# Finer hand-offs in the sorted-expert and recurrence phase: layer-norm moments by part, recurrence input matmul in quarters, Vector work reordered

A Trainium2 kernel in raw Bass, reviewed for correctness before it was run.

## The reference

~~~python
import numpy as np
import jax
import jax.numpy as jnp
def _softmax(x, axis=-1):
    return jax.nn.softmax(x, axis=axis)
def _gelu(x):
    return jax.nn.gelu(x, approximate=True)
def _silu(x):
    return jax.nn.silu(x)
def _sigmoid(x):
    return jax.nn.sigmoid(x)
def _layernorm(x, axis=-1, eps=1e-05):
    m = jnp.mean(x, axis=axis, keepdims=True)
    v = jnp.var(x, axis=axis, keepdims=True)
    return (x - m) / jnp.sqrt(v + eps)
def _scatter_add(tgt, idx, src, axis=0):
    return tgt.at[idx].add(src)
def _segment_sum(src, seg, n):
    return jax.ops.segment_sum(src, seg, n)
kernel_name = 'mk_hybrid_d1_jaxref_r8_7ec2b7'
def setup_inputs(seed: int=0):
    np.random.seed(seed)
    _w = jnp.asarray
    def _L0_attn_a_setup():
        import jax, jax.numpy as jnp
        import numpy as np
        N_SCALES = 11
        D4 = [0.4829629131445341, 0.8365163037378079, 0.2241438680420134, -0.1294095225512604]
        B, N, D, H = (4, 256, 128, 16)
        HD = D // H
        def _shift(t, offset):
            return jnp.pad(t, ((0, 0), (0, 0), (offset, 0), (0, 0)))[:, :, :t.shape[2], :]
        key = jax.random.key(seed)
        ks = jax.random.split(key, 10)
        s = 0.02
        return {'x': jax.random.normal(ks[0], (B, N, D), jnp.float32), 'W_qkv': jax.random.normal(ks[1], (3 * D, D), jnp.float32) * s, 'b_qkv': jnp.zeros((3 * D,), jnp.float32), 'W_out': jax.random.normal(ks[2], (D, D), jnp.float32) * s, 'b_out': jnp.zeros((D,), jnp.float32), 'W_gate': jax.random.normal(ks[3], (D, D), jnp.float32) * s, 'b_gate': jnp.full((D,), 2.0, jnp.float32), 'scale_gain': jnp.zeros((N_SCALES, H), jnp.float32), 'W_qscale': jax.random.normal(ks[4], (N_SCALES, HD), jnp.float32) * 0.01, 'identity_bypass': jnp.full((H,), -4.0, jnp.float32)}
    _L0_attn_a_in = _L0_attn_a_setup()
    def _L0_attn_b_setup():
        import jax, jax.numpy as jnp
        import numpy as np
        LN_EPS = 1e-05
        key = jax.random.key(seed)
        ks = jax.random.split(key, 4)
        B_, S, D = (32, 128, 128)
        return {'x': jax.random.normal(ks[0], (B_, S, D), dtype=jnp.float32), 'A': jax.random.normal(ks[1], (D, D), dtype=jnp.float32) * 0.01, 'B': jax.random.normal(ks[2], (D, D), dtype=jnp.float32) * 0.01, 'C': jax.random.normal(ks[3], (D, D), dtype=jnp.float32) * 0.01, 'gamma': jnp.ones((D,), dtype=jnp.float32), 'beta': jnp.zeros((D,), dtype=jnp.float32)}
    _L0_attn_b_in = _L0_attn_b_setup()
    def _L0_ffn_setup():
        import jax, jax.numpy as jnp
        import numpy as np
        DIM, HIDDEN, E = (128, 512, 8)
        B, L = (2, 256)
        key = jax.random.key(seed)
        ks = jax.random.split(key, 6)
        s_in = 1.0 / np.sqrt(DIM)
        s_h = 1.0 / np.sqrt(HIDDEN)
        return {'x': jax.random.normal(ks[0], (B, L, DIM), dtype=jnp.float32), 'Wg': jax.random.uniform(ks[1], (E, DIM), jnp.float32, -s_in, s_in), 'W1': jax.random.uniform(ks[2], (E, DIM, HIDDEN), jnp.float32, -s_in, s_in), 'b1': jax.random.uniform(ks[3], (E, HIDDEN), jnp.float32, -s_in, s_in), 'W2': jax.random.uniform(ks[4], (E, HIDDEN, DIM), jnp.float32, -s_h, s_h), 'b2': jax.random.uniform(ks[5], (E, DIM), jnp.float32, -s_h, s_h)}
    _L0_ffn_in = _L0_ffn_setup()
    _d = {'L0_attn_a_x': _L0_attn_a_in['x'], 'L0_attn_a_W_qkv': _L0_attn_a_in['W_qkv'], 'L0_attn_a_b_qkv': _L0_attn_a_in['b_qkv'], 'L0_attn_a_W_out': _L0_attn_a_in['W_out'], 'L0_attn_a_b_out': _L0_attn_a_in['b_out'], 'L0_attn_a_W_gate': _L0_attn_a_in['W_gate'], 'L0_attn_a_b_gate': _L0_attn_a_in['b_gate'], 'L0_attn_a_scale_gain': _L0_attn_a_in['scale_gain'], 'L0_attn_a_W_qscale': _L0_attn_a_in['W_qscale'], 'L0_attn_a_identity_bypass': _L0_attn_a_in['identity_bypass'], 'L0_attn_b_A': _L0_attn_b_in['A'], 'L0_attn_b_B': _L0_attn_b_in['B'], 'L0_attn_b_C': _L0_attn_b_in['C'], 'L0_attn_b_gamma': _L0_attn_b_in['gamma'], 'L0_attn_b_beta': _L0_attn_b_in['beta'], 'L0_ffn_Wg': _L0_ffn_in['Wg'], 'L0_ffn_W1': _L0_ffn_in['W1'], 'L0_ffn_b1': _L0_ffn_in['b1'], 'L0_ffn_W2': _L0_ffn_in['W2'], 'L0_ffn_b2': _L0_ffn_in['b2']}
    _x0 = _d['L0_attn_a_x']
    _d['L0_attn_a_x'] = jax.random.normal(jax.random.fold_in(jax.random.key(seed), 1), (16, 512, 128), dtype=_x0.dtype)
    del _x0
    return _d
def reference(L0_attn_a_x, L0_attn_a_W_qkv, L0_attn_a_b_qkv, L0_attn_a_W_out, L0_attn_a_b_out, L0_attn_a_W_gate, L0_attn_a_b_gate, L0_attn_a_scale_gain, L0_attn_a_W_qscale, L0_attn_a_identity_bypass, L0_attn_b_A, L0_attn_b_B, L0_attn_b_C, L0_attn_b_gamma, L0_attn_b_beta, L0_ffn_Wg, L0_ffn_W1, L0_ffn_b1, L0_ffn_W2, L0_ffn_b2):
    def _L0_attn_a_ref(x, W_qkv, b_qkv, W_out, b_out, W_gate, b_gate, scale_gain, W_qscale, identity_bypass):
        import jax, jax.numpy as jnp
        import numpy as np
        N_SCALES = 11
        D4 = [0.4829629131445341, 0.8365163037378079, 0.2241438680420134, -0.1294095225512604]
        B, N, D, H = (4, 256, 128, 16)
        HD = D // H
        def _shift(t, offset):
            return jnp.pad(t, ((0, 0), (0, 0), (offset, 0), (0, 0)))[:, :, :t.shape[2], :]
        Bx, Nx, Dx = x.shape
        qkv = x @ W_qkv.T + b_qkv
        q, k, v = jnp.split(qkv, 3, axis=-1)
        q = q.reshape(Bx, Nx, H, HD).transpose(0, 2, 1, 3)
        k = k.reshape(Bx, Nx, H, HD).transpose(0, 2, 1, 3)
        v = v.reshape(Bx, Nx, H, HD).transpose(0, 2, 1, 3)
        q_offset = jnp.einsum('bhnd,sd->bhns', q, W_qscale)
        prior = scale_gain.T[None, :, None, :]
        gains = jax.nn.softmax(q_offset + prior, axis=-1)
        out = jnp.zeros_like(q)
        for j in range(N_SCALES):
            d = 1 << j
            g_j = gains[:, :, :, j:j + 1]
            for tau, h_coef in enumerate(D4):
                offset = d * tau
                if offset >= Nx:
                    continue
                k_s = k if offset == 0 else _shift(k, offset)
                v_s = v if offset == 0 else _shift(v, offset)
                qk = jnp.sum(q * k_s, axis=-1, keepdims=True)
                out = out + g_j * h_coef * qk * v_s
        bypass = jax.nn.softplus(identity_bypass)[None, :, None, None]
        local_qk = jnp.sum(q * k, axis=-1, keepdims=True)
        out = out + bypass * local_qk * v
        gathered = out.transpose(0, 2, 1, 3).reshape(Bx, Nx, Dx)
        gate = jax.nn.sigmoid(x @ W_gate.T + b_gate)
        return gathered * gate @ W_out.T + b_out
    def _L0_attn_b_ref(x, A, B, C, gamma, beta):
        import jax, jax.numpy as jnp
        import numpy as np
        LN_EPS = 1e-05
        batch, seq_len, d = x.shape
        xb = jnp.einsum('bsd,ed->sbe', x, B)
        def step(h, xb_t):
            h = jnp.tanh(h @ A.T + xb_t)
            y = h @ C.T
            return (h, y)
        h0 = jnp.zeros((batch, d), dtype=x.dtype)
        _, ys = jax.lax.scan(step, h0, xb)
        out = jnp.transpose(ys, (1, 0, 2)) + x
        mu = jnp.mean(out, axis=-1, keepdims=True)
        var = jnp.mean(jnp.square(out - mu), axis=-1, keepdims=True)
        return (out - mu) * jax.lax.rsqrt(var + LN_EPS) * gamma + beta
    def _L0_ffn_ref(x, Wg, W1, b1, W2, b2):
        import jax, jax.numpy as jnp
        import numpy as np
        DIM, HIDDEN, E = (128, 512, 8)
        B, L = (2, 256)
        gate_logits = jnp.einsum('bld,ed->ble', x, Wg)
        top1 = jnp.argmax(gate_logits, axis=-1)
        out = jnp.zeros_like(x)
        for e in range(E):
            mask = (top1 == e)[..., None]
            h = jax.nn.gelu(jnp.einsum('bld,dh->blh', x, W1[e]) + b1[e], approximate=False)
            y = jnp.einsum('blh,hd->bld', h, W2[e]) + b2[e]
            out = jnp.where(mask, y, out)
        return out
    x = L0_attn_a_x
    x = x + _L0_attn_a_ref(_layernorm(x, axis=-1), L0_attn_a_W_qkv, L0_attn_a_b_qkv, L0_attn_a_W_out, L0_attn_a_b_out, L0_attn_a_W_gate, L0_attn_a_b_gate, L0_attn_a_scale_gain, L0_attn_a_W_qscale, L0_attn_a_identity_bypass)
    x = x + _L0_ffn_ref(_layernorm(x, axis=-1), L0_ffn_Wg, L0_ffn_W1, L0_ffn_b1, L0_ffn_W2, L0_ffn_b2)
    x = x + _L0_attn_b_ref(_layernorm(x, axis=-1), L0_attn_b_A, L0_attn_b_B, L0_attn_b_C, L0_attn_b_gamma, L0_attn_b_beta)
    x = x + _L0_ffn_ref(_layernorm(x, axis=-1), L0_ffn_Wg, L0_ffn_W1, L0_ffn_b1, L0_ffn_W2, L0_ffn_b2)
    return x
_drawn_inputs = setup_inputs
def setup_inputs(seed=0):
    import zlib
    import numpy as np
    out = dict(_drawn_inputs(seed))
    spreads = {'L0_attn_a_b_qkv': (0.0, 0.443),
     'L0_attn_a_b_out': (0.0, 0.1),
     'L0_attn_a_b_gate': (2.0, 0.6),
     'L0_attn_a_scale_gain': (0.0, 0.8),
     'L0_attn_a_identity_bypass': (-4.0, 0.6),
     'L0_attn_b_gamma': (1.0, 0.2),
     'L0_attn_b_beta': (0.0, 0.1)}
    factors = {'L0_attn_a_W_qkv': 3.324,
     'L0_attn_a_W_out': 3.277,
     'L0_attn_a_W_gate': 8.0,
     'L0_attn_a_W_qscale': 8.0,
     'L0_attn_b_A': 8.0,
     'L0_attn_b_B': 4.987,
     'L0_attn_b_C': 5.377}
    for name, (base, spread) in spreads.items():
        noise = np.random.default_rng([zlib.crc32(name.encode()), seed]).standard_normal(out[name].shape)
        drawn = base * np.exp(spread * noise) if base else spread * noise
        out[name] = jnp.asarray(drawn.astype(out[name].dtype))
    for name, factor in factors.items():
        out[name] = (out[name] * factor).astype(out[name].dtype)
    return out
~~~

## The kernel before

This version passed the check below.

Parts that the change does not touch are left out, as marked.

~~~python
from collections import namedtuple
from contextlib import ExitStack
import numpy as np
import concourse.bass as bass
from concourse import mybir
F32 = mybir.dt.float32
F32R = mybir.dt.float32r
I32 = mybir.dt.int32
ACT = mybir.ActivationFunctionType
ALU = mybir.AluOpType
X_AXIS = mybir.AxisListType.X
ds = bass.ds
P = 128
NB, NT, D, H, NS, NE, NH = 16, 512, 128, 16, 11, 8, 512
HD = D // H
TILES = NB * NT // P
TT = P // NB
CT = 32
CW = CT * NB
TPC = CW // P
CHUNKS = NT // CT
Job = namedtuple("Job", "first chunks tiles slots")
def job(first, chunks):
    tiles = chunks * CW // P
    return Job(first, chunks, tiles, -(-(tiles + NE - 1) // PACK) * PACK)
PACK = 8
assert NE == 8
JOB = [job(0, 4), job(4, 4), job(8, 4), job(12, 4)] + [job(0, 4), job(4, 4), job(8, 4), job(12, 2), job(14, 2)]
JOBS, PASS1 = len(JOB), 4
CHUNKS_BEFORE = [sum(x.chunks for x in JOB[:n]) for n in range(JOBS + 1)]
TILES_BEFORE = [sum(x.tiles for x in JOB[:n]) for n in range(JOBS + 1)]
SLOTS_BEFORE = [sum(x.slots for x in JOB[:n]) for n in range(JOBS + 1)]
GT, ST = max(x.tiles for x in JOB), max(x.slots for x in JOB)
GC = GT * P // CW
HC = NH // P
RING = 8
EPS = 1e-5
D4 = [0.4829629131445341, 0.8365163037378079, 0.2241438680420134, -0.1294095225512604]
POW = [1 << m for m in range(9)]
TRI = [3 << m for m in range(8)]
PAD = 96 * NB
C_ID, C_UP, C_BLK, C_SEL = 0, 128, 256, 384
C_HM = C_SEL + 64
C_REV = C_HM + H
C_KT = C_REV + NE
C_SI = C_KT + GT
C_PW = C_SI + ST
C_KEPT = C_PW + ST
C_ESEL = C_KEPT
C_ALL = C_ESEL + 8 * P
# ... lines 51 to 72 left out
        self.base, self.n = 0, total
    def done(self, ins):
        ins.then_inc(self.sem, 1)
        self.n += 1
    def wait(self):
        self.eng.wait_ge(self.sem, self.base + self.n)
def active(i):
    last = CT * (i + 1) - 1
    g0 = [m for m in range(8) if POW[m] <= last]
    g1 = [m for m in range(8) if TRI[m] <= last]
    return g0, g1, POW[8] <= last
def products_of(i):
    g0, g1, g2 = active(i)
    return 1 + len(g0) + len(g1) + int(g2)
def pool_products(i):
    return min(4, len(active(i)[1]) - 1) + int(active(i)[2])
RANGES = [(1, 2), (2, 3), (3, 4), (4, 6), (6, 8), (8, 12), (12, CHUNKS - 1)]
for _lo, _hi in RANGES:
    assert all(active(x) == active(_lo) for x in range(_lo, _hi))
POOL_BEFORE = [sum(pool_products(x) for x in range(i)) for i in range(CHUNKS + 1)]
PRODUCTS_BEFORE = [sum(products_of(x) for x in range(i)) for i in range(CHUNKS + 1)]
def chunk_of(slot, h):
    return None if slot.pair is None else 2 * slot.pair + h
Slot = namedtuple("Slot", "tiles prep gather pair")
SLOTS = [
    Slot(None, 0, None, None),
    Slot(0, 1, None, None),
    Slot(1, 2, None, 0),
    Slot(2, 3, 1, 1),
    Slot(3, 4, 2, 2),
    Slot(4, None, 3, 3),
    Slot(None, 5, 4, 4),
    Slot(5, None, None, 5),
    Slot(None, 6, 5, 6),
    Slot(6, 7, None, 7),
    Slot(7, 8, 6, None),
    Slot(8, None, 7, None),
]
PREP_STEPS = [16 + 3 * q for q in range(GC)]
LEAD = 6
def pieces_after(n, h, k):
    lead = LEAD if h == 0 else 0
    if k < lead:
        return []
# ... lines 117 to 119 left out
def build(nc, a, consts, out):
    with ExitStack() as ctx:
        def sb(name, shape, dt=F32):
            return ctx.enter_context(nc.sbuf_tensor(name, shape, dt))
        def sem(name):
            return ctx.enter_context(nc.semaphore(name))
        xs = [nc.dram_tensor(f"sorted_x{f}", (ST * P, D), F32, kind="Internal").ap() for f in range(2)]
        ys = [nc.dram_tensor(f"sorted_y{f}", (ST * P, D), F32, kind="Internal").ap() for f in range(2)]
        X = sb("X", [P, TILES * D])
        XN = sb("XN", [P, TILES * D])
# ... lines 130 to 135 left out
        outT = sb("outT", [P, D])
        abcT = sb("abcT", [P, 3 * D])
        qkvb = sb("qkvb", [P, 4])
        halfgb = sb("halfgb", [P, 1])
# ... lines 140 to 147 left out
        nums = sb("nums", [P, 4])
        raw = sb("raw", [P, TILES * 6])
        mean = sb("mean", [P, TILES])
        rstd = sb("rstd", [P, TILES])
        raw2 = sb("raw2", [P, TPC * 6])
        mean2 = sb("mean2", [P, TPC])
# ... lines 154 to 165 left out
        K = sb("K", [P, PAD + NB * NT])
        V = sb("V", [P, PAD + NB * NT])
# ... lines 168 to 173 left out
        NPROD, NTERM = 5, 6
# ... lines 175 to 190 left out
        def in_k(n):
            if kat[0] < PAD + NB * NT < kat[0] + n:
                kat[0] = PAD + NB * NT
            kat[0] += n
            end = kat[0] % (PAD + NB * NT)
            return (K if kat[0] <= PAD + NB * NT else V)[:, end - n:end]
        w1b = [in_k(NH) for _ in range(RING)]
        xsb = [in_k(P) for _ in range(RING)]
# ... lines 199 to 212 left out
        bank = [ctx.enter_context(nc.psum_tensor(f"bank{j}", [P, 512], F32)) for j in range(8)]
# ... lines 214 to 222 left out
        S = {n: sem(n) for n in names}
# ... lines 224 to 262 left out
        def _(sp):
# ... lines 264 to 308 left out
            def store_output(n):
                sp.wait_ge(S["f_added"], n + 1)
                first = JOB[n].first * TPC
                with sp.Fori(first, first + JOB[n].tiles) as t:
                    sp.dma_start(x_dram(out, t), X[:, ds(t * D, D)]).then_inc(S["out_stored"], 16)
            for n in range(JOBS):
                if n >= PASS1 + 2:
                    store_output(n - 2)
                tiles(n)
# ... lines 318 to 321 left out
        def _(pool):
            step = Steps(pool, S["pool_step"])
            for k, x in enumerate((-0.5, 0.5, 1.0 / D, EPS)):
                last = nc.gpsimd.memset(nums[:, k:k + 1], x)
            step.done(last)
            step.wait()
            def moments(r, mu, rs, n):
                def op(dst, x, y, o):
                    return nc.gpsimd.tensor_tensor(dst, x, y, o)
# ... lines 331 to 348 left out
            MOMENTS = 4
            def statistics_of(r):
                pool.wait_ge(S["stats"], (r + 1) * GC)
                ts = slice(r * GT, (r + 1) * GT)
                moments(raw[:, r * GT * 6:(r + 1) * GT * 6], mean[:, ts], rstd[:, ts], GT).then_inc(S["rstd"], 1)
            def chunk(i, kind, nxt):
                n, base, adds = products_of(kind), before(i, kind), spread_before(i, kind)
                pool.wait_ge(S["q_ready"], i + 1)
                pool.wait_ge(S["kv_ready"], i * 2 + 2)
                if later(i):
                    pool.wait_ge(S["products_used"], base)
                for j in range(pool_products(kind)):
                    shift = shifts_of(kind)[n - pool_products(kind) + j]
                    nc.gpsimd.tensor_tensor(pool_prod[j], qT, sl(K, i * CW + (PAD - NB * shift), CW),
                                            ALU.mult).then_inc(S["pool_products"], 1)
                if later(i):
                    pool.wait_ge(S["gated"], i)
                for j in range(1, n):
                    pool.wait_ge(S["terms_ready"], base + (j + 1))
                    if j > 1:
                        pool.wait_ge(S["terms_added"], adds + (j - 1))
                    nc.gpsimd.tensor_tensor(acc, acc if j > 1 else term[0], term[j % NTERM],
                                            ALU.add).then_inc(S["terms_added"], 1)
            statistics_of(0)
            chunk(0, 0, 1)
            for lo, hi in RANGES:
                if lo < CHUNKS // GC:
                    statistics_of(lo)
                with pool.Fori(lo, hi) as i:
                    chunk(i, lo, i + 1)
            chunk(CHUNKS - 1, CHUNKS - 1, None)
            def scatter(n):
                pool.wait_ge(S["f_xn"], CHUNKS_BEFORE[n + 1])
                pool.wait_ge(S["f_slots_ready"], 2 * n + 1)
                if n < 2:
                    pool.wait_ge(S["zeros_written"], 16 * 2 * ((ST + 3) // 4))
                else:
                    pool.wait_ge(S["f_hidden"], SLOTS_BEFORE[n - 1])
                for t in range(JOB[n].tiles):
                    g = JOB[n].first * TPC + t
                    at = TILES_BEFORE[n] + t
                    nc.gpsimd.indirect_dma_start(
                        out=xs[n % 2], out_offset=bass.IndirectOffsetOnAxis(ap=slot_i[:, at:at + 1], axis=0),
                        in_=XN[:, g * D:(g + 1) * D], in_offset=None).then_inc(S["f_scattered"], 16)
            def gather(n):
                pool.wait_ge(S["f_scattered"], 16 * TILES_BEFORE[n + 1])
                for u in range(2):
                    pool.wait_ge(ys_out[u], 16 * SLOTS_BEFORE[n + 1] // 2)
                for t in range(JOB[n].tiles):
                    g = JOB[n].first * TPC + t
                    at = TILES_BEFORE[n] + t
                    nc.gpsimd.indirect_dma_start(
                        out=XN[:, g * D:(g + 1) * D], out_offset=None, in_=ys[n % 2],
                        in_offset=bass.IndirectOffsetOnAxis(ap=slot_i[:, at:at + 1], axis=0),
                    ).then_inc(S["f_gathered"], 16)
            def moments_in(c):
                pool.wait_ge(S["r_stats"], c + 1)
                moments(raw3[:], mean3[:], rstd3[:], TPC).then_inc(S["r_rstd"], 1)
            def moments_out(c):
                pool.wait_ge(S["r_stats2"], c + 1)
                moments(raw2[:], mean2[:], rstd2[:], TPC).then_inc(S["r_rstd2"], 1)
            def recurrence_moments(c):
                if c is not None:
                    if c + 1 < CHUNKS:
                        moments_in(c + 1)
                    if c > 0:
                        moments_out(c - 1)
            for slot in SLOTS:
                if slot.pair == 0:
                    gather(0)
                    moments_in(0)
                recurrence_moments(chunk_of(slot, 0))
                if slot.prep == JOBS - 1:
                    moments_out(CHUNKS - 1)
                if slot.prep is not None:
                    pool.wait_ge(S["f_stats"], CHUNKS_BEFORE[slot.prep + 1])
                    w = JOB[slot.prep].tiles
                    moments(raw[:, 0:6 * w], mean[:, 0:w], rstd[:, 0:w], w).then_inc(S["f_rstd"], 1)
                if slot.gather is not None:
                    gather(slot.gather)
                recurrence_moments(chunk_of(slot, 1))
                if slot.prep is not None:
                    scatter(slot.prep)
            gather(JOBS - 1)
        @block.scalar
        def _(act):
            def load(dst, src):
                act.dma_start(dst, src).then_inc(S["weights_in"], 16)
            for j in range(3):
                load(wload[:, j * D:(j + 1) * D], a["W_qkv"][j * D:(j + 1) * D, :])
            for j, n in enumerate(["W_gate", "W_out", "A", "B", "C"]):
                load(wload[:, (3 + j) * D:(4 + j) * D], a[n])
            load(small[0:NE, 0:D], a["Wg"])
            load(small[0:32, P:2 * P], a["b1"].rearrange("e (c p) -> (e c) p", p=P))
            with nc.allow_non_contiguous_dma(reason="a few small vectors become columns"):
                load(qkvb[:, 0:3], a["b_qkv"].rearrange("(a p) -> p a", p=P))
                load(qkvb[:, 3:4], a["b_gate"].rearrange("(p a) -> p a", a=1))
                load(byp[:, 0:1], bass.AP(a["identity_bypass"].tensor, 0, [[1, H], [0, HD], [1, 1]]))
                load(srows.rearrange("s (h i) -> s h i", i=HD),
# ... lines 448 to 516 left out
            def tokens_out(n, q):
                m = CHUNKS_BEFORE[n] + q
                act.wait_ge(S["f_xT_psum"], m + 1)
                act.wait_ge(S["f_lT_psum"], m)
                nc.scalar.activation(xnT[:], bank[1][:], ACT.Copy).then_inc(S["f_xT"], 1)
            def logits_out(n):
                act.wait_ge(S["f_lT_psum"], CHUNKS_BEFORE[n + 1])
                act.wait_ge(S["f_lg_psum"], n)
                h = 32 * JOB[n].chunks
                nc.scalar.activation(lT[0:h, :], bank[4][0:h, :], ACT.Copy).then_inc(S["f_lT"], 1)
            def turned(n, s):
# ... lines 528 to 569 left out
        def _(pe):
# ... lines 571 to 585 left out
            def keys_values(n, j):
                if j == 0:
                    pe.wait_ge(S["xT_ready"], n + 1)
                nc.tensor.matmul(bank[2 + j][:], projT[:, (1 + j) * D:(2 + j) * D], xnT[:],
                                 start=True, stop=True).then_inc(S["kv_psum"], 1)
            def queries(n):
                nc.tensor.matmul(bank[1][:], projT[:, 0:D], xnT[:], start=True, stop=True).then_inc(S["q_psum"], 1)
            def logits(n):
                pe.wait_ge(S["q_ready"], n + 1)
# ... lines 595 to 600 left out
                last.then_inc(S["logits"], 1)
            def weight_rows(n, first, end):
                pe.wait_ge(S["weights_ready"], n + 1)
                for c in range(first, end):
# ... lines 605 to 618 left out
            def chunk(i, kind, nxt):
# ... lines 620 to 623 left out
                pe.wait_ge(S["products_ready"], vector_before(i, kind) + 1)
                nc.tensor.matmul(bank[6][:], blkw[:], prod[0], start=True, stop=True).then_inc(S["products_used"], 1)
                pe.wait_ge(S["rows_ready"], i * 3 + 3)
                nc.tensor.matmul(bank[1][:], projT[:, 3 * D:4 * D], xnT[:], start=True, stop=True).then_inc(S["gate_psum"], 1)
                count = [0]
                mine = products_of(kind) - pool_products(kind)
# ... lines 630 to 647 left out
                def next_queries():
                    pe.wait_ge(S["gate_taken"], i + 1)
                    queries(nxt)
                reduce(g0, 4, () if nxt is None else (
                    lambda: None, lambda: tokens(nxt), lambda: None, lambda: keys_values(nxt, 0)))
                reduce(g1, 5, () if nxt is None else (lambda: keys_values(nxt, 1), lambda: None, next_queries))
                if g2:
                    product = next_product()
                    pe.wait_ge(S["a0_ready"], i + 1)
                    nc.tensor.matmul(bank[4][0:32, :], sel[0], product, start=True,
                                     stop=True).then_inc(S["products_used"], 1)
                j = 0
                for g, ms in enumerate((g0, g1, [0] if g2 else [])):
                    if ms and g < 2:
                        pe.wait_ge(S[f"a{g}_low"], i + 1)
                    for k, m in enumerate(ms):
# ... lines 664 to 667 left out
                        if g == 2:
                            pe.wait_ge(S["a2_ready"], i + (1 - g2_first))
                            nc.tensor.matmul(bank[6 + j % 2][:], lhs[0:H, :].bitcast(F32), af[0][0:H, :], start=True,
                                             stop=True).then_inc(S["spread_ready"], 1)
                            continue
                        nc.tensor.matmul(bank[6 + j % 2][:], lhs, ah[g][:], start=True, stop=False)
                        nc.tensor.matmul(bank[6 + j % 2][:], lhs, al[g][:], start=False, stop=True).then_inc(
                            S["spread_ready"], 1)
                        if nxt is not None and (g, k) == (0, 0):
                            logits(nxt)
                        if later(i) and (g, k) == (0, 2):
                            output(i - 1)
                        if nxt is not None and j >= 9 and j - 9 < TPC:
                            if later(i) and j == 9:
                                pe.wait_ge(S["resid"], i)
                            weight_rows(nxt, j - 9, TPC if j == products_of(kind) - 1 else j - 8)
            tokens(0)
            keys_values(0, 0)
# ... lines 686 to 699 left out
            def prep_columns(n, q):
                m = CHUNKS_BEFORE[n] + q
                pe.wait_ge(S["f_xn"], m + 1)
                pe.wait_ge(S["f_xT"], m)
                columns(bank[1], (JOB[n].first + q) * CW).then_inc(S["f_xT_psum"], 1)
            def prep_logits(n, q):
                pe.wait_ge(S["f_xT"], CHUNKS_BEFORE[n] + q + 1)
                if q == 0:
                    pe.wait_ge(S["f_slots_ready"], 2 * n)
                nc.tensor.matmul(bank[4][32 * q:32 * q + 32, :], wgT[:], xnT[:], start=True,
                                 stop=True).then_inc(S["f_lT_psum"], 1)
            def logit_rows(n):
                pe.wait_ge(S["f_lT"], n + 1)
                h = 32 * JOB[n].chunks
                for c in range(TPC):
                    last = nc.tensor.transpose(bank[1][:, c * P:c * P + h], lT[0:h, c * P:(c + 1) * P], ident[0:h, 0:h])
                last.then_inc(S["f_lg_psum"], 1)
            def counts(n):
                w = JOB[n].tiles * NE
                pe.wait_ge(S["f_onehot"], n + 1)
                nc.tensor.matmul(bank[4][:, 0:w], cst[:, C_UP:C_UP + P], oh[:, 0:w], start=True, stop=True)
                nc.tensor.matmul(bank[4][:, w:2 * w], ones[:], oh[:, 0:w], start=True, stop=True).then_inc(S["f_counts"], 1)
            def turn(n, s):
                pe.wait_ge(xs_in[s % RING], 16 * (SLOTS_BEFORE[n] // RING + s // RING + 1))
                pe.wait_ge(S["f_turned"], SLOTS_BEFORE[n] + s)
                nc.tensor.transpose(bank[0][:, 0:P], xsb[s % RING], ident).then_inc(S["f_transposed"], 1)
            def hidden(n, s, half):
# ... lines 727 to 732 left out
                for c in (2 * half, 2 * half + 1):
                    last = nc.tensor.matmul(bank[2 + u][:, c * P:(c + 1) * P], w1b[s % RING][:, c * P:(c + 1) * P],
                                            xTb[u], start=True, stop=True)
                if half:
                    last.then_inc(S["f_hidden"], 1)
            def result(n, s, half, words):
                u = s % 2
                e = expert(words, s)
                if half == 0:
                    pe.wait_ge(S["f_gelu"], SLOTS_BEFORE[n] + s + 1)
                    pe.wait_ge(S["f_y_ready"], SLOTS_BEFORE[n] + s)
                for c in (2 * half, 2 * half + 1):
                    last = nc.tensor.matmul(bank[5][:, 0:D], hT[u][:, c * P:(c + 1) * P],
                                            w2[:, ds(e * (HC * D) + c * D, D)], start=(c == 0), stop=(c == HC - 1),
                                            skip_group_check=True)
                if half:
                    last.then_inc(S["f_y_psum"], 1)
            def piece(n, s, part, words):
                if part == 0 and s + 1 < JOB[n].slots:
                    turn(n, s + 1)
                if part in (1, 2):
                    hidden(n, s, part - 1)
                if part in (3, 4) and s > 0:
                    result(n, s - 1, part - 3, words)
            def recurrence_columns(c):
                pe.wait_ge(S["r_xn"], c + 1)
                if c > 1:
                    pe.wait_ge(S["r_stats2"], c - 1)
                columns(bank[1], c * CW).then_inc(S["r_xT_psum"], 1)
            def recurrence_inputs(c):
                pe.wait_ge(S["r_xT"], c + 1)
                nc.tensor.matmul(bank[6 + c % 2][:], abcT[:, D:2 * D], xrT, start=True, stop=True,
                                 skip_group_check=True).then_inc(S["r_xb"], 1)
            def recurrence_output(c):
                u = c % 2
                for k in range(TPC):
                    last = nc.tensor.matmul(bank[1][:, k * D:(k + 1) * D], hid[u][:, k * P:(k + 1) * P],
                                            abcT[:, 2 * D:3 * D], start=True, stop=True)
                last.then_inc(S["r_y"], 1)
            def recurrence_step(c, k):
                u = c % 2
                prev = hid[u][:, (k - 1) * NB:k * NB] if k else hid[1 - u][:, CW - NB:CW]
                pe.wait_ge(S["h_ready"], c * CT + k + 1)
                for q in range(4):
                    last = nc.tensor.matmul(bank[6 + u][32 * q:32 * q + 32, k * NB:(k + 1) * NB],
                                            abcT[:, 32 * q:32 * q + 32], prev, start=False, stop=True,
                                            skip_group_check=True)
                last.then_inc(S["step_psum"], 1)
            pe.wait_ge(S["w2_in"], 32)
            for slot in SLOTS:
                if slot.pair == 0:
                    recurrence_columns(0)
                    recurrence_inputs(0)
                for h in range(2):
                    c = chunk_of(slot, h)
                    for k in range(CT):
                        if c is not None:
                            recurrence_step(c, k)
                            if k == 2 and c > 0:
                                if h == 1 and slot.prep is not None:
                                    pe.wait_ge(S["f_lg"], slot.prep + 1)
                                recurrence_output(c - 1)
                            if k == 13 and c + 1 < CHUNKS:
                                recurrence_columns(c + 1)
                            if k == 18 and c + 1 < CHUNKS:
                                recurrence_inputs(c + 1)
                        if slot.tiles is not None:
                            if h == 0 and k == LEAD:
                                pe.wait_ge(S["f_slots_ready"], 2 * slot.tiles + 2)
                                words = packed_experts(pe, slot.tiles)
                                turn(slot.tiles, 0)
                            for s, part in pieces_after(slot.tiles, h, k):
                                piece(slot.tiles, s, part, words)
                        if slot.prep is not None and h == 0:
                            if k == PREP_STEPS[0] and c is not None:
                                pe.wait_ge(S["r_xT"], c + 2)
                            if k == PREP_STEPS[0] and slot.prep == JOBS - 1:
                                pe.wait_ge(S["r_stats2"], CHUNKS)
                            if k in PREP_STEPS[:JOB[slot.prep].chunks]:
                                prep_columns(slot.prep, PREP_STEPS.index(k))
                            if k - 2 in PREP_STEPS[:JOB[slot.prep].chunks]:
                                prep_logits(slot.prep, PREP_STEPS.index(k - 2))
                            if k == CT - 2:
                                logit_rows(slot.prep)
                        if slot.prep is not None and h == 1 and k == 6:
                            counts(slot.prep)
                if slot.tiles is not None:
                    for half in range(2):
# ... lines 821 to 825 left out
        def _(dve):
            V_ = nc.vector
# ... lines 828 to 850 left out
            V_.tensor_scalar(outT[:], bank[1][:, 0:D], 0.5, None, ALU.mult)
            V_.tensor_copy(abcT[:], bank[1][:, D:4 * D])
            step.wait()
            V_.tensor_copy(wgT[:, 0:NE], bank[2][:, 0:NE])
# ... lines 855 to 860 left out
            def stats(r):
                for n in range(r * GC, (r + 1) * GC):
                    dve.wait_ge(x_in[n % 4], 16 * TPC * (n // 4 + 1))
                    statistics(lambda c: X[:, n * CW + c * D:n * CW + (c + 1) * D],
                               lambda c: raw[:, 6 * (n * TPC + c):6 * (n * TPC + c + 1)], S["stats"])
            def normalise(n):
                if later(n):
                    dve.wait_ge(S["xT_psum"], n)
                for c in range(TPC):
                    last = V_.tensor_scalar(xn[0][:, c * D:(c + 1) * D], sl(X, n * CW + c * D, D),
                                            sl(mean, n * TPC + c, 1), sl(rstd, n * TPC + c, 1), ALU.subtract, ALU.mult)
                last.then_inc(S["xn_ready"], 1)
            def shift_logits(n):
# ... lines 874 to 912 left out
            STEPS = 3
            def chunk(i, kind, nxt):
# ... lines 915 to 918 left out
                def product(j):
                    if j >= NPROD:
                        dve.wait_ge(S["products_used"], base + (j - NPROD + 1))
                    elif later(i):
                        dve.wait_ge(S["products_used"], base)
                    V_.tensor_tensor(prod[j % NPROD], qT, sl(K, i * CW + (PAD - NB * shifts[j]), CW),
# ... lines 925 to 933 left out
                def make_term(j):
                    if j == 0:
                        dve.wait_ge(S["products_used"], base + 1)
                    else:
                        dve.wait_ge(S["spread_ready"], adds + j)
                    if j >= NTERM:
                        dve.wait_ge(S["terms_added"], adds + max(1, j - NTERM))
                    elif later(i):
                        dve.wait_ge(S["terms_added"], adds)
                    V_.tensor_tensor(term[j % NTERM], bank[6 + j % 2][:], sl(V, i * CW + (PAD - NB * shifts[j]), CW),
# ... lines 944 to 966 left out
                for j in range(1, n):
                    make_term(j)
                    if later(i) and j == 5:
                        residual(i - 1)
                    if nxt is not None:
# ... lines 972 to 977 left out
            stats(0)
            dve.wait_ge(S["rstd"], 1)
            normalise(0)
            shift_logits(0)
# ... lines 982 to 984 left out
            for lo, hi in RANGES:
                start = step.n
                if lo < CHUNKS // GC:
                    stats(lo)
                    dve.wait_ge(S["rstd"], lo + 1)
                with dve.Fori(lo, hi) as i:
                    step.enter(start, i - lo, STEPS)
                    chunk(i, lo, i + 1)
                    assert step.n == STEPS
                step.leave(start + (hi - lo) * STEPS)
            chunk(CHUNKS - 1, CHUNKS - 1, None)
            gate(CHUNKS - 1, PRODUCTS_BEFORE[CHUNKS] - CHUNKS)
            residual(CHUNKS - 1)
            dve.wait_ge(S["resid"], CHUNKS)
            def normalised(chunk, t, mu, rs, ready):
                for c in range(TPC):
                    at = chunk * CW + c * D
                    last = V_.tensor_scalar(XN[:, at:at + D], X[:, at:at + D], mu[:, t + c:t + c + 1],
                                            rs[:, t + c:t + c + 1], ALU.subtract, ALU.mult)
                last.then_inc(ready, 1)
            def prep_stats(n, q):
                at = (JOB[n].first + q) * CW
                statistics(lambda c: X[:, at + c * D:at + (c + 1) * D],
                           lambda c: raw[:, 6 * (q * TPC + c):6 * (q * TPC + c + 1)], S["f_stats"])
            def prep_normalise(n, q):
                dve.wait_ge(S["f_rstd"], n + 1)
                normalised(JOB[n].first + q, q * TPC, mean, rstd, S["f_xn"])
            def v3(t):
                return t.rearrange("p (g e) -> p g e", e=NE)
            def choose(n):
                g, w = JOB[n].tiles, JOB[n].tiles * NE
                full = [P, g, NE]
                lg_, tmp_, m_ = v3(lg[:, 0:w]), v3(tmp[:, 0:w]), m64[:, 0:g]
                rev = cst[:, C_REV:C_REV + NE].unsqueeze(1).broadcast_to(full)
                dve.wait_ge(S["f_lg_psum"], n + 1)
                V_.tensor_copy(lg[:, 0:w].rearrange("p (q c e) -> p q c e", c=TPC, e=NE),
                               bank[1][:].rearrange("p (c q e) -> p q c e", q=4, e=32)[:, 0:JOB[n].chunks, :, 0:NE]
                               ).then_inc(S["f_lg"], 1)
                dve.wait_ge(S["f_lg"], n + 1)
                step.done(V_.tensor_reduce(m_, lg_, X_AXIS, ALU.max))
                step.wait()
                step.done(V_.tensor_tensor(tmp_, lg_, m_.unsqueeze(2).broadcast_to(full), ALU.is_equal))
                step.wait()
                step.done(V_.tensor_tensor(tmp_, tmp_, rev, ALU.mult))
                step.wait()
                step.done(V_.tensor_reduce(m_, tmp_, X_AXIS, ALU.max))
                step.wait()
# ... lines 1032 to 1094 left out
            def add_results(n):
                dve.wait_ge(S["f_gathered"], 16 * TILES_BEFORE[n + 1])
                at, w = JOB[n].first * CW, JOB[n].chunks * CW
                V_.tensor_tensor(X[:, at:at + w], X[:, at:at + w], XN[:, at:at + w], ALU.add).then_inc(S["f_added"], 1)
                dve.wait_ge(S["f_added"], n + 1)
            def in_stats(c):
                at = c * CW
                statistics(lambda k: X[:, at + k * D:at + (k + 1) * D], lambda k: raw3[:, 6 * k:6 * k + 6], S["r_stats"])
# ... lines 1103 to 1105 left out
            def in_columns(c):
                dve.wait_ge(S["r_xT_psum"], c + 1)
                if c:
                    dve.wait_ge(S["r_xb"], c)
                V_.tensor_copy(xrT, bank[1][:]).then_inc(S["r_xT"], 1)
            def out_stats(c):
                dve.wait_ge(S["r_y"], c + 1)
# ... lines 1113 to 1134 left out
            for slot in SLOTS:
                if slot.pair == 0:
                    add_results(0)
                    in_stats(0)
                    in_normalise(0)
                    in_columns(0)
                for h in range(2):
                    c, n = chunk_of(slot, h), slot.prep if h == 0 else None
                    chunks = 0 if n is None else JOB[n].chunks
                    tiles = iter(())
                    if slot.tiles is not None:
                        half = JOB[slot.tiles].slots // 2
                        tiles = iter(range(half - 1) if h == 0 else range(half - 1, 2 * half))
                    def results(count):
                        for _ in range(count):
                            s = next(tiles, None)
                            if s is not None:
                                result(slot.tiles, s, words)
                    early = chunks if n is None or n < PASS1 else chunks - 1
                    if slot.tiles is not None and h == 0:
                        dve.wait_ge(S["f_slots_ready"], 2 * slot.tiles + 2)
                        words = packed_experts(dve, slot.tiles)
                    if c is not None and c + 1 < CHUNKS:
                        in_stats(c + 1)
                    if h == 1 and slot.prep is not None:
                        choose(slot.prep)
                        results(1)
                    for q in range(early):
                        prep_stats(n, q)
                    if c is not None and c > 0:
                        out_stats(c - 1)
                    if n == JOBS - 1:
                        out_stats(CHUNKS - 1)
                        out_residual(CHUNKS - 1)
                        dve.wait_ge(S["r_out"], CHUNKS)
                    results(1)
                    if c is not None and c + 1 < CHUNKS:
                        in_normalise(c + 1)
                    if c is not None and c > 0:
                        out_residual(c - 1)
                        dve.wait_ge(S["r_out"], c)
                    for q in range(early, chunks):
                        prep_stats(n, q)
                    results(1)
                    if h == 1 and slot.prep is not None:
                        experts_tiles(slot.prep)
                        results(1)
                        token_slots(slot.prep)
                        results(1)
                        tile_experts(slot.prep)
                        results(1)
                    elif h == 1:
                        results(2)
                    if c is not None and c + 1 < CHUNKS:
                        in_columns(c + 1)
                    for q in range(chunks):
                        prep_normalise(n, q)
                        results(1)
                    results(ST)
                    if h == 0 and slot.gather is not None:
                        add_results(slot.gather)
            add_results(JOBS - 1)
_ARGS = {
    "x": "L0_attn_a_x", "W_qkv": "L0_attn_a_W_qkv", "b_qkv": "L0_attn_a_b_qkv", "W_out": "L0_attn_a_W_out",
    "b_out": "L0_attn_a_b_out", "W_gate": "L0_attn_a_W_gate", "b_gate": "L0_attn_a_b_gate",
    "scale_gain": "L0_attn_a_scale_gain", "W_qscale": "L0_attn_a_W_qscale",
    "identity_bypass": "L0_attn_a_identity_bypass", "A": "L0_attn_b_A", "B": "L0_attn_b_B", "C": "L0_attn_b_C",
    "gamma": "L0_attn_b_gamma", "beta": "L0_attn_b_beta", "Wg": "L0_ffn_Wg", "W1": "L0_ffn_W1", "b1": "L0_ffn_b1",
    "W2": "L0_ffn_W2", "b2": "L0_ffn_b2",
}
def kernel(**inputs):
    import concourse.bacc as _bacc
    from concourse.bass_utils import run_bass_kernel_spmd as _run
    nc = _bacc.Bacc("TRN2", target_bir_lowering=False, num_devices=1)
    arrays, args = {}, {}
    for short, name in _ARGS.items():
        arr = np.ascontiguousarray(inputs[name])
        arrays[f"in_{short}"] = arr
        args[short] = nc.dram_tensor(f"in_{short}", arr.shape, mybir.dt.from_np(arr.dtype), kind="ExternalInput").ap()
    arrays["in_consts"] = constants()
    consts = nc.dram_tensor("in_consts", (P, C_ALL), F32, kind="ExternalInput").ap()
    out = nc.dram_tensor("out_x", (NB, NT, D), F32, kind="ExternalOutput").ap()
    build(nc, args, consts, out)
    r = _run(nc, [arrays], core_ids=[0])
    return r.results[0]["out_x"]
~~~

## The change

The change shortens stalls in the phase where the recurrence and the expert feed-forward run interleaved. Pool computes the prep moments of the second pass in two parts and counts `f_rstd` in chunks, so that Vector can normalise the early chunks before the last chunk's moments exist. The 512-column input projection of the next chunk becomes four 128-column matmuls at steps 18 to 21, so that no single recurrence step waits behind a long matmul. On Vector, `choose` moves ahead of `in_stats`, and the `results` calls are spread again around the recurrence work.

~~~diff
--- before.py
+++ after.py
@@ -90,8 +90,11 @@
 for _lo, _hi in RANGES:
     assert all(active(x) == active(_lo) for x in range(_lo, _hi))
 POOL_BEFORE = [sum(pool_products(x) for x in range(i)) for i in range(CHUNKS + 1)]
 PRODUCTS_BEFORE = [sum(products_of(x) for x in range(i)) for i in range(CHUNKS + 1)]
+def stats_parts(n):
+    chunks = JOB[n].chunks
+    return [(0, chunks)] if n < PASS1 else [(0, chunks - 1), (chunks - 1, chunks)]
 def chunk_of(slot, h):
     return None if slot.pair is None else 2 * slot.pair + h
 Slot = namedtuple("Slot", "tiles prep gather pair")
 SLOTS = [
@@ -420,11 +423,13 @@
                 recurrence_moments(chunk_of(slot, 0))
                 if slot.prep == JOBS - 1:
                     moments_out(CHUNKS - 1)
                 if slot.prep is not None:
-                    pool.wait_ge(S["f_stats"], CHUNKS_BEFORE[slot.prep + 1])
-                    w = JOB[slot.prep].tiles
-                    moments(raw[:, 0:6 * w], mean[:, 0:w], rstd[:, 0:w], w).then_inc(S["f_rstd"], 1)
+                    for first, end in stats_parts(slot.prep):
+                        pool.wait_ge(S["f_stats"], CHUNKS_BEFORE[slot.prep] + end)
+                        ts = slice(first * TPC, end * TPC)
+                        moments(raw[:, 6 * first * TPC:6 * end * TPC], mean[:, ts], rstd[:, ts],
+                                (end - first) * TPC).then_inc(S["f_rstd"], end - first)
                 if slot.gather is not None:
                     gather(slot.gather)
                 recurrence_moments(chunk_of(slot, 1))
                 if slot.prep is not None:
@@ -758,12 +763,16 @@
                 pe.wait_ge(S["r_xn"], c + 1)
                 if c > 1:
                     pe.wait_ge(S["r_stats2"], c - 1)
                 columns(bank[1], c * CW).then_inc(S["r_xT_psum"], 1)
-            def recurrence_inputs(c):
+            def recurrence_inputs(c, quarters):
                 pe.wait_ge(S["r_xT"], c + 1)
-                nc.tensor.matmul(bank[6 + c % 2][:], abcT[:, D:2 * D], xrT, start=True, stop=True,
-                                 skip_group_check=True).then_inc(S["r_xb"], 1)
+                for q in quarters:
+                    cs = slice(q * P, (q + 1) * P)
+                    last = nc.tensor.matmul(bank[6 + c % 2][:, cs], abcT[:, D:2 * D], xrT[:, cs], start=True,
+                                            stop=True, skip_group_check=True)
+                if 3 in quarters:
+                    last.then_inc(S["r_xb"], 1)
             def recurrence_output(c):
                 u = c % 2
                 for k in range(TPC):
                     last = nc.tensor.matmul(bank[1][:, k * D:(k + 1) * D], hid[u][:, k * P:(k + 1) * P],
@@ -781,9 +790,9 @@
             pe.wait_ge(S["w2_in"], 32)
             for slot in SLOTS:
                 if slot.pair == 0:
                     recurrence_columns(0)
-                    recurrence_inputs(0)
+                    recurrence_inputs(0, range(4))
                 for h in range(2):
                     c = chunk_of(slot, h)
                     for k in range(CT):
                         if c is not None:
@@ -793,10 +802,10 @@
                                     pe.wait_ge(S["f_lg"], slot.prep + 1)
                                 recurrence_output(c - 1)
                             if k == 13 and c + 1 < CHUNKS:
                                 recurrence_columns(c + 1)
-                            if k == 18 and c + 1 < CHUNKS:
-                                recurrence_inputs(c + 1)
+                            if 18 <= k < 22 and c + 1 < CHUNKS:
+                                recurrence_inputs(c + 1, [k - 18])
                         if slot.tiles is not None:
                             if h == 0 and k == LEAD:
                                 pe.wait_ge(S["f_slots_ready"], 2 * slot.tiles + 2)
                                 words = packed_experts(pe, slot.tiles)
@@ -1006,9 +1015,9 @@
                 at = (JOB[n].first + q) * CW
                 statistics(lambda c: X[:, at + c * D:at + (c + 1) * D],
                            lambda c: raw[:, 6 * (q * TPC + c):6 * (q * TPC + c + 1)], S["f_stats"])
             def prep_normalise(n, q):
-                dve.wait_ge(S["f_rstd"], n + 1)
+                dve.wait_ge(S["f_rstd"], CHUNKS_BEFORE[n] + q + 1)
                 normalised(JOB[n].first + q, q * TPC, mean, rstd, S["f_xn"])
             def v3(t):
                 return t.rearrange("p (g e) -> p g e", e=NE)
             def choose(n):
@@ -1153,24 +1162,27 @@
                     early = chunks if n is None or n < PASS1 else chunks - 1
                     if slot.tiles is not None and h == 0:
                         dve.wait_ge(S["f_slots_ready"], 2 * slot.tiles + 2)
                         words = packed_experts(dve, slot.tiles)
-                    if c is not None and c + 1 < CHUNKS:
-                        in_stats(c + 1)
                     if h == 1 and slot.prep is not None:
                         choose(slot.prep)
                         results(1)
+                    if c is not None and c + 1 < CHUNKS:
+                        in_stats(c + 1)
                     for q in range(early):
                         prep_stats(n, q)
                     if c is not None and c > 0:
                         out_stats(c - 1)
                     if n == JOBS - 1:
                         out_stats(CHUNKS - 1)
                         out_residual(CHUNKS - 1)
                         dve.wait_ge(S["r_out"], CHUNKS)
-                    results(1)
+                    if h == 1:
+                        results(1)
                     if c is not None and c + 1 < CHUNKS:
                         in_normalise(c + 1)
+                    if h == 1:
+                        results(1)
                     if c is not None and c > 0:
                         out_residual(c - 1)
                         dve.wait_ge(S["r_out"], c)
                     for q in range(early, chunks):
@@ -1181,11 +1193,9 @@
                         results(1)
                         token_slots(slot.prep)
                         results(1)
                         tile_experts(slot.prep)
-                        results(1)
-                    elif h == 1:
-                        results(2)
+                    results(1)
                     if c is not None and c + 1 < CHUNKS:
                         in_columns(c + 1)
                     for q in range(chunks):
                         prep_normalise(n, q)
~~~

## The check

The check is the build for the chip, then a run in the instruction-level simulator with its race detector on. The run must end, and the outputs must be finite and agree with the reference within bounds. The ways it can end:

A. it passes
B. a data race: two accesses to the same memory (SBUF, PSUM or DRAM) that nothing orders, a PSUM bank conflict among them
C. a semaphore race: a wait that different increments can meet, or an increment or clear that is not ordered with a wait and can change what the wait sees
D. deadlock or hang: instructions wait on each other for ever, whether the build finds the cycle, the simulator stops, or the run times out
E. NaN or inf turns up in an output or on the way
F. wrong values: finite, but they differ from the reference by more than the check allows
G. a read of memory that was never written or still holds another tile's data, or an access out of bounds
H. the build refuses the kernel: no space, an operand or instruction that the hardware rules do not allow, or a check of the builder such as low-precision accumulation
I. the chip stops the program with an error

## The review, before the run

**Moments by part: safe.**
- `stats_parts` gives (0,4) in pass one, and (0,3),(3,4) or (0,1),(1,2) later. This matches `early = chunks - 1` on Vector.
- Pool waits for `CHUNKS_BEFORE + end`, and `f_stats` rises once per chunk.
- `f_rstd` rises by `end - first`, 32 in all. `prep_normalise` waits for `CHUNKS_BEFORE[n] + q + 1`, which the right part covers for each q.
- The slices of `raw`, `mean` and `rstd` are disjoint between parts. The next job overwrites them only after the last q has waited.
- The increments of 3 or 4 on a compute instruction are new here. They are a small risk at build time.

**xrT and r_xb: safe.** Only the quarter with `3 in quarters` increments `r_xb`, once per chunk. `in_columns` waits for it before overwriting `xrT`. The target bank `6 + (c+1) % 2` is not the one the running chunk uses.

**Written bits of banks 6 and 7: wrong.** Every quarter is issued with `start=True`. The Trainium skill's PSUM page says such a matmul clears the bits of the whole 2 KiB bank in the quadrants it writes, not only of its own columns.
- After quarter 3, only columns 384..511 have their bit set.
- `recurrence_step` adds with `start=False`, so steps 0..23 (columns 0..383) overwrite the projected input and only steps 24..31 add to it.
- Most of the input is lost, and the values would be finite and far off. `start=(q == 0)` would be right.
- Chunk 0 has the same fault through `range(4)`. This shows only if the run ends.

**Vector order against PE order: the least trusted place.** Count the `results(1)` calls before `in_columns(c + 1)` when h is 1 and the slot has a prep.
- Before: after `choose`, before `in_normalise`, after the residual, after `experts_tiles`, after `token_slots`, after `tile_experts`. That is 6.
- Now there is another after `in_normalise`, and the last one is kept as the common tail. That is 7.
- Without a prep the count stays 4. With h = 0 it stays 2.

A 16-tile job has 24 slots, so half is 12. In h = 1 the iterator starts at slot 11, and the seventh result is slot 17. PE finishes result 17 in `piece(18, part 4)`, which is index (18-12)*5+4 = 34 of the 60 pieces of that half.

The body of `pieces_after` is partly left out. If it spreads 60 pieces evenly over 32 steps, then floor(60*18/32) = 33 pieces (34 if rounded up) are issued before k = 18. Index 34 comes within k = 18, after the recurrence code of that step.

At k = 18 PE first runs `recurrence_inputs(c + 1, [0])`, which waits for `r_xT` ≥ c+2. Only `in_columns(c + 1)` raises it, and Vector reaches that only after result 17. Vector waits for PE's result and PE waits for Vector's copy: a cycle. The old sixth result needed index 29, issued at k = 15.

It would strike first in `Slot(1, 2, None, 0)`, h = 1, c = 1. Only a faster spread, such as two pieces per step, would escape it (index 34 at k = 17).

**Other waits checked.**
- k = 2 needs `f_lg`, which `choose` raises before any result.
- k = 13 needs `r_xn` after two results, index 9, and 24 pieces have gone by then.
- With h = 0, the two results before `prep_normalise` need index 14. The 16-slot job 7 has issued 15 pieces by k = 16, which is just enough.
- Moving `in_stats` behind `choose` reverses no dependency. Its Pool consumer `moments_in` comes later as well.

**Races.** Same-engine order and the existing semaphores still cover `raw3`, `XN` and bank 1.

The hang, if the spread is even, comes before any output can be compared. Otherwise the cleared bits give wrong values.

A 0.05, B 0.03, C 0.02, D 0.50, E 0.01, F 0.35, G 0.01, H 0.02, I 0.01

Forecast: D

## The result

The version deadlocked.

~~~text
DeadlockException: Deadlock detected!
simulate(): machine quiescent with 22 timeline(s) still parked — deadlock:
  core 0 I-1266: parked on SemWait { wait: SyncWait { sync_type: semaphore, id: 178, ant_name: Some("f_y_ready"), wait_mode: sem_ge_imm, wait_value: Some(42), wait_reg: None }, receive_overhead_ns: 0 }
  core 0 I-20334: parked on DeviceAcquire { device: Engine { engine: PE, component: WAIT_STAGE }, role: OTHER, parts: DeviceParts { mask: 65535, mode: 0 } }
  core 0 I-20334: parked on SemWait { wait: SyncWait { sync_type: semaphore, id: 152, ant_name: Some("r_xT"), wait_mode: sem_ge_imm, wait_value: Some(3), wait_reg: None }, receive_overhead_ns: 29 }
  core 0 I-20336: parked on DeviceAcquire { device: Engine { engine: PE, component: WAIT_STAGE }, role: OTHER, parts: DeviceParts { mask: 65535, mode: 0 } }
  core 0 I-33306: parked on SemWait { wait: SyncWait { sync_type: semaphore, id: 177, ant_name: Some("f_y_psum"), wait_mode: sem_ge_imm, wait_value: Some(42), wait_reg: None }, receive_overhead_ns: 11 }
  core 0 I-5766: parked on SemWait { wait: SyncWait { sync_type: semaphore, id: 148, ant_name: Some("r_stats"), wait_mode: sem_ge_imm, wait_value: Some(4), wait_reg: None }, receive_overhead_ns: 35 }
  core 0 I-5767: parked on DeviceAcquire { device: Engine { engine: Pool, component: WAIT_STAGE }, role: OTHER, parts: DeviceParts { mask: 65535, mode: 0 } }
  core 0 I-5768: parked on DeviceAcquire { device: Engine { engine: Pool, component: WAIT_STAGE }, role: OTHER, parts: DeviceParts { mask: 65535, mode: 0 } }
  core 0 I-5770: parked on DeviceAcquire { device: Engine { engine: Pool, component: WAIT_STAGE }, role: OTHER, parts: DeviceParts { mask: 65535, mode: 0 } }
  core 0 I-5771: parked on DeviceAcquire { device: Engine { engine: Pool, component: WAIT_STAGE }, role: OTHER, parts: DeviceParts { mask: 65535, mode: 0 } }
  core 0 I-5772: parked on DeviceAcquire { device: Engine { engine: Pool, component: WAIT_STAGE }, role: OTHER, parts: DeviceParts { mask: 65535, mode: 0 } }
  core 0 I-5774: parked on DeviceAcquire { device: Engine { engine: Pool, component: WAIT_STAGE }, role: OTHER, parts: DeviceParts { mask: 65535, mode: 0 } }
  core 0 I-5775: parked on DeviceAcquire { device: Engine { engine: Pool, component: WAIT_STAGE }, role: OTHER, parts: DeviceParts { mask: 65535, mode: 0 } }
  core 0 I-5777: parked on DeviceAcquire { device: Engine { engine: Pool, component: WAIT_STAGE }, role: OTHER, parts: DeviceParts { mask: 65535, mode: 0 } }
  core 0 I-5783: parked on Devic
~~~

## The repair

A later version passed the same check. Against the failing version:

~~~diff
--- before.py
+++ after.py
@@ -762,19 +762,19 @@
             def recurrence_columns(c):
                 pe.wait_ge(S["r_xn"], c + 1)
                 if c > 1:
                     pe.wait_ge(S["r_stats2"], c - 1)
                 columns(bank[1], c * CW).then_inc(S["r_xT_psum"], 1)
             def recurrence_inputs(c, quarters):
                 pe.wait_ge(S["r_xT"], c + 1)
                 for q in quarters:
                     cs = slice(q * P, (q + 1) * P)
-                    last = nc.tensor.matmul(bank[6 + c % 2][:, cs], abcT[:, D:2 * D], xrT[:, cs], start=True,
+                    last = nc.tensor.matmul(bank[6 + c % 2][:, cs], abcT[:, D:2 * D], xrT[:, cs], start=(q == 0),
                                             stop=True, skip_group_check=True)
                 if 3 in quarters:
                     last.then_inc(S["r_xb"], 1)
             def recurrence_output(c):
                 u = c % 2
                 for k in range(TPC):
                     last = nc.tensor.matmul(bank[1][:, k * D:(k + 1) * D], hid[u][:, k * P:(k + 1) * P],
                                             abcT[:, 2 * D:3 * D], start=True, stop=True)
                 last.then_inc(S["r_y"], 1)
@@ -1188,19 +1188,20 @@
                     for q in range(early, chunks):
                         prep_stats(n, q)
                     results(1)
                     if h == 1 and slot.prep is not None:
                         experts_tiles(slot.prep)
                         results(1)
                         token_slots(slot.prep)
                         results(1)
                         tile_experts(slot.prep)
-                    results(1)
+                    else:
+                        results(1)
                     if c is not None and c + 1 < CHUNKS:
                         in_columns(c + 1)
                     for q in range(chunks):
                         prep_normalise(n, q)
                         results(1)
                     results(ST)
                     if h == 0 and slot.gather is not None:
                         add_results(slot.gather)
             add_results(JOBS - 1)
~~~

## Which parts matter

Each of these was run through the same check:

- only the part of the repair at lines 771 to 771 (from `last = nc.tensor.matmul(bank[6 + c % 2][:, cs], abcT[:, D:2 * D], xrT[`) of the failing version: deadlocked, as before
- only the part of the repair at lines 1197 to 1197 (from `results(1)`) of the failing version: gave wrong values ("output 0 (16, 512, 128): relative error 1.279e-01 (under 2e-2 is asked for); farthest at (8, 387, 78): -0.2838898301124573 for -2.3884143829345703")

## Why

**Two faults.** The version deadlocks, and behind the deadlock it also computes wrong values. The run that repairs only `results(1)` shows this.

**The count that closes the cycle.** In `Slot(1, 2, None, 0)` job 1 has 16 tiles and therefore 24 slots, so `half` is 12. In h = 1 Vector's iterator is `range(half - 1, 2 * half)` and starts at slot 11. Before the change, six `results(1)` calls stood ahead of `in_columns(c + 1)` when h was 1 and the slot had a prep, so Vector went as far as slot 16.

The change added a call after `in_normalise(c + 1)`. It also kept the call after `tile_experts` as an unconditional tail. That makes seven, so Vector must finish slot 17 first. Without a prep the count stays at four, and with h = 0 at two.

**Order on each engine, c = 1, h = 1.**
- PE at k = 18 runs `recurrence_inputs(c + 1, [k - 18])`, which waits at `pe.wait_ge(S["r_xT"], c + 1)` with argument 2, that is for 3. The matmul of result 17 that raises `f_y_psum` comes later in its program. It belongs to the pieces of slot 18.
- Vector comes to its seventh result, slot 17, before `in_columns(2)`. Job 0 gave 24 increments of `f_y_psum`, so slot 17 of job 1 is the 42nd.
- In the printed code only `in_columns` raises `r_xT`. Chunks 0 and 1 have brought it to 2.

PE thus waits for Vector's `in_columns(2)`, and Vector waits for PE's result 17. These are the tool's `r_xT` with `wait_value: Some(3)` and `f_y_psum` with `Some(42)`.

Of the other waits, `r_stats` with `Some(4)` is Pool in `moments_in(3)`, waiting for Vector's `in_stats(3)` in the next slot. The holder of the `f_y_ready` wait is among the lines left out. `Slot(0, 1, None, None)` also runs seven results in h = 1, but with no recurrence chunk there is no `in_columns` to hold back.

**The second fault.** Each quarter is issued with `start=True`. The Trainium skill's PSUM page says that such a first matmul clears the written bits of the whole bank in the quadrants it covers, and leaves the data. After quarter 3 only columns 384 to 511 have their bits set. `recurrence_step` uses `start=False` on 16 columns per step. Steps 0 to 23 therefore overwrite the projected input, and only steps 24 to 31 add to it.

**What the repair does.** The `else:` before `results(1)` restores six calls with a prep and leaves four and two elsewhere. Slot 17 then comes after `in_columns`, which breaks the cycle in the program order. Run alone it ends and gives relative error 1.279e-01. The worst point is token 387, which is step 3 of chunk 12 and lies in the overwritten range.

`start=(q == 0)` clears the bank once; later quarters find clear bits and write. Run alone it deadlocks as before, so it has nothing to do with the hang. Both together pass, and both are cures.

The split moments, the counts of `f_rstd`, the move of `choose` and the quarters themselves stay in the passing version and are not at fault.

**Not settled.** The body of `pieces_after` is partly left out, so the step at which PE would issue result 17 cannot be counted. The message shows only that it had not completed when PE stopped.

## On a chip

The hang would occur on a chip too, since each engine's program order closes the cycle whatever the timing; the Trainium skill's "Debugging Trainium Hangs" page names unsatisfiable semaphore waits as a cause of kernel hangs. With the hang removed, the `start=True` quarters would give wrong numbers and no error, as the Trainium skill's PSUM page reports from trn2 measurements. No chip run is shown.

## The review in hindsight

The review forecast D and named the cycle that the tool reported. The deciding step was to count the `results(1)` calls ahead of `in_columns(c + 1)`: "That is 7." From there it reached slot 17 of job 1, the wait for `r_xT` ≥ c+2 and the place `Slot(1, 2, None, 0)`, h = 1, c = 1. The waits for 42 and 3 agree with this.

It also found the second fault, the four `start=True` quarters, and gave `start=(q == 0)` as the remedy. The repair uses the same expression, and the run with only the deadlock removed gave wrong values.

It put D above F because a hang comes before any comparison of outputs, which is the order seen. The even spread of pieces was an assumption about lines left out, and the review said so; there is no real flaw in the step that decided the letter.

## What to carry to other kernels

When blocking work is moved about in one engine's program, recount for every branch how many blocking items come before each hand-off that another engine needs, and find where that engine produces the last of them. One extra item ahead of a hand-off can turn a tight schedule into a cycle. When one matmul is split by columns into several over the same quadrants of one PSUM bank and later matmuls accumulate there, check that the first part issued carries the start flag and that no later part does, since a later one clears the written bits of the parts before it. Look for a second fault behind a hang, since no output is compared until the hang is gone.
